# A change to a kernel

A Trainium2 kernel in Tile. Each change is traced through the code before it is run; then its result is given, and at the end why.

## The inputs

From the reference program:

~~~python
kernel_name = 'mk_adj_preln_d2_adj_512_5e125e'
~~~

The reference program's inputs, by name, type and shape:

~~~text
x: float32 [128, 128, 512]
adj: float32 [128, 128, 128]
L0_gnn_W1: float32 [1024, 512]
L0_gnn_b1: float32 [1024]
L0_gnn_gamma: float32 [1024]
L0_gnn_beta: float32 [1024]
L0_gnn_W2: float32 [512, 1024]
L0_gnn_b2: float32 [512]
L1_gnn_W: float32 [512, 1024]
~~~

## The kernel

This version passes the check below.

~~~python
from contextlib import ExitStack
import concourse.bass as bass
import concourse.tile as tile
from concourse import mybir
from concourse._compat import with_exitstack
FP = mybir.dt.float32
FR = mybir.dt.float32r
AF = mybir.ActivationFunctionType
ALU = mybir.AluOpType
AX = mybir.AxisListType
PSUM = bass.MemoryType.PSUM
DRAM = bass.MemoryType.DRAM
EPS_LN = 1e-5
EPS_DEG = 1e-6
TINY = 1.1754943508222875e-38
DOWN = 1.0 - 2.0**-13
ONE_UP = 1.0 + 2.0**-12
DOWN_12 = 2.0**-12
@with_exitstack
def gnn_kernel(
    ctx: ExitStack,
    tc: tile.TileContext,
    x: bass.AP,
    adj: bass.AP,
    w1t: bass.AP,
    b1: bass.AP,
    gamma: bass.AP,
    beta: bass.AP,
    w2t: bass.AP,
    b2: bass.AP,
    wt: bass.AP,
    out: bass.AP,
):
    nc = tc.nc
    N, C, D = x.shape
    DH = w1t.shape[1]
    P = 128
    B = 32
    Q = P // B
    KD, KH = D // P, DH // P
    assert C == P and D == 512 and DH == 2 * D
    ADD, SUB, MUL, MAX, AND = ALU.add, ALU.subtract, ALU.mult, ALU.max, ALU.bitwise_and
    copy = nc.scalar.activation
    HALVES = slice(0, 512), slice(512, 1024)
    const = ctx.enter_context(tc.tile_pool(name="const", bufs=1))
    left = ctx.enter_context(tc.tile_pool(name="left", bufs=1))
    pool = ctx.enter_context(tc.tile_pool(name="pool", bufs=1))
    dram = ctx.enter_context(tc.tile_pool(name="dram", bufs=3, space=DRAM))
    psum = ctx.enter_context(tc.tile_pool(name="psum", bufs=6, space=PSUM))
    def combine(eng, dst, a, b, op):
        width = 256 if eng is nc.gpsimd else dst.shape[1]
        for c in range(0, dst.shape[1], width):
            s = slice(c, c + width)
            eng.tensor_tensor(dst[:, s], a[:, s], b[:, s], op)
    FILL, FILL_DIFF = [], []
    def fill(columns, diff=False):
        (FILL_DIFF if diff else FILL).append(columns)
    def filled(t, todo):
        while todo:
            columns = todo.pop()
            while columns > 0:
                w = min(columns, 512)
                nc.tensor.matmul(t[:, :w], eps.to_broadcast([P, P]), eps.to_broadcast([P, w]),
                                 start=True, stop=True, skip_group_check=True)
                columns -= w
        return t
    def bank(name):
        return filled(psum.tile([P, 512], FP, tag="w", name=name), FILL)
    def small_bank(name):
        return filled(psum.tile([P, 512], FP, tag="n", name=name, bufs=2), FILL)
    done = set()
    def stage(f):
        def run(g, *a):
            key = f, g, *(v for v in a if type(v) is int)
            if 0 <= g < N and key not in done:
                done.add(key)
                f(g, *a)
        run.f = f
        return run
    SPARE = {}
    def place(p, shape, tag, name, g):
        at = SPARE_AT.get((g, name))
        if at is None:
            return p.tile(shape, FP, tag=tag, name=name)
        part, i = at
        if part not in SPARE:
            SPARE[part] = const.tile([P, 4, 512], FP, tag=part, name=part + "s")
        width = 1
        for v in shape[1:]:
            width *= v
        t = SPARE[part].rearrange("p k c -> p (k c)")[:, 512 * i : 512 * i + width]
        if len(shape) == 3:
            return t.rearrange("p (k c) -> p k c", c=shape[2])
        if len(shape) == 4:
            return t.rearrange("p (i k c) -> p i k c", i=shape[1], c=shape[3])
        return t
    D_, E_ = N - 2, N - 1
    SPARE_AT = {
        (E_, "nb"): ("w10d", 0), (E_, "nt"): ("w10d", 2),
        (E_, "nh"): ("w10h", 0), (E_, "nl"): ("w10h", 2), (E_, "nd"): ("w10l", 0), (D_, "hh"): ("w10l", 2), (D_, "hl"): ("w10l", 3),
        (D_, "hd"): ("w11h", 0), (E_, "hh"): ("w11h", 1), (E_, "hl"): ("w11h", 2), (E_, "hd"): ("w11h", 3),
        (D_, "bh"): ("w11l", 0), (D_, "bl"): ("w11l", 1), (D_, "bd"): ("w11l", 2),
        (E_, "g"): ("w11d", 0), (E_, "h3"): ("w11d", 1), (D_, "gb_t"): ("w11d", 2), (E_, "o"): ("w11d", 3),
    }
    b1_bc = const.tile([P, DH], FP, name="b1_bc")
    b2_bc = const.tile([P, D], FP, name="b2_bc")
    c0 = const.tile([P, D], FP, name="c0")
    gb = const.tile([P, 2, KH], FP, name="gb")
    eps = const.tile([P, 1], FP, name="eps")
    eps_root = const.tile([P, 1], FP, name="eps_root")
    nc.vector.memset(eps, EPS_LN)
    class Half:
        def __init__(self, name):
            self.name = name
            self.raw = const.tile([P, KD, 512], FP, tag=name + "d", name=name + "r")
            self.h, self.l = (const.tile([P, KD, 512], FP, tag=name + m, name=name + m).bitcast(FR)
                              for m in "hl")
            self.d = None
        def high(self, i):
            c = slice(2 * i, 2 * i + 2)
            copy(self.h[:, c], self.raw[:, c], AF.Copy, scale=DOWN / 4096.0)
        def low(self, i):
            c = slice(2 * i, 2 * i + 2)
            nc.vector.scalar_tensor_tensor(self.l[:, c], self.h[:, c], -4096.0, self.raw[:, c], MUL, ADD)
        def rest(self, i, eng=None):
            if self.d is None:
                self.d = const.tile([P, KD, 512], FP, tag=self.name + "d", name=self.name + "d").bitcast(FR)
            if eng:
                if eng is nc.gpsimd:
                    for k in (2 * i, 2 * i + 1):
                        combine(eng, self.d[:, k], self.l[:, k], self.h[:, k], SUB)
                    return
                c = slice(2 * i, 2 * i + 2)
                eng.tensor_tensor(self.d[:, c], self.l[:, c], self.h[:, c], SUB)
                return
            for k in (2 * i, 2 * i + 1):
                b = bank("wd")
                nc.tensor.matmul(b, UNIT[0], self.l[:, k], start=True, stop=False)
                nc.tensor.matmul(b, UNIT[1], self.h[:, k], start=False, stop=True)
                copy(self.d[:, k], b, AF.Copy)
    w1, w2, w3 = ([Half(f"w{n}{i}") for i in range(2)] for n in (1, 2, 3))
    UNIT = []
    def unit():
        t = pool.tile([P, 3, P], FP, tag="anp", name="unit").bitcast(FR)
        zero = pool.tile([P, P], FP, tag="ant", name="zero")
        nc.gpsimd.memset(zero, 0.0)
        for i, v in enumerate((1.0, -1.0)):
            nc.gpsimd.affine_select(out=t[:, i], in_=zero, compare_op=ALU.not_equal, fill=v, base=0,
                                    pattern=[[-1, P]], channel_multiplier=1)
            UNIT.append(t[:, i])
    def load_w1(half, i):
        src = w1t.rearrange("(k p) h -> p k h", p=P)
        c = slice(2 * i, 2 * i + 2)
        nc.sync.dma_start(out=w1[half].raw[:, c], in_=src[:, c, HALVES[half]])
    def load_w2(half):
        src = w2t.rearrange("(j k a) o -> j a k o", j=Q, a=B)
        for j in range(Q):
            nc.sync.dma_start(out=w2[half].raw[B * j : B * (j + 1)],
                              in_=src[j, :, KD * half : KD * (half + 1)])
    def load_w3(half):
        src = wt.rearrange("(n j k a) o -> n j a k o", n=2, j=Q, a=B)
        for j in range(Q):
            nc.sync.dma_start(out=w3[half].raw[B * j : B * (j + 1)], in_=src[1 - half, j])
    def scale_w2(k, eng):
        t = w2[k // KD].raw[:, k % KD]
        if eng is nc.scalar:
            copy(t, t, AF.Copy, scale=vector_of(1, k))
        else:
            eng.tensor_scalar(t, t, vector_of(1, k), None, MUL)
    def load_bias(dst, src):
        nc.sync.dma_start(out=dst, in_=src.partition_broadcast(P))
    def load_affine():
        for j in range(Q):
            for i, v in enumerate((beta, gamma)):
                nc.gpsimd.dma_start(
                    out=gb[B * j : B * (j + 1), i].rearrange("a (l m) -> a l m", m=2),
                    in_=v.rearrange("(l a) (j m) -> j a l m", a=B, j=Q)[j])
    def vector_of(i, k):
        c = 2 * (k % 4) + k // 4
        return gb[:, i, c : c + 1]
    BETA = []
    def beta_row(k):
        if not BETA:
            BETA.append(bank("pc"))
        nc.tensor.matmul(BETA[0], vector_of(0, k).to_broadcast([P, P]), w2[k // KD].raw[:, k % KD],
                         start=(k == 0), stop=(k == KH - 1))
    def beta_out():
        nc.vector.tensor_scalar(c0, BETA[0], DOWN_12, None, MUL)
    X, ADJ, ADJB, ANT = {}, {}, {}, {}
    def load_blocks(dst, src, queue=nc.sync):
        for j in range(Q):
            queue.dma_start(
                out=dst[B * j : B * (j + 1)].rearrange("b (i a) -> b i a", a=B),
                in_=src.rearrange("(i b) (j a) -> j b i a", b=B, a=B)[j],
            )
    @stage
    def load_x(g):
        X[g] = pool.tile([P, D], FP, tag="x", name="x_t", bufs=6)
        nc.sync.dma_start(out=X[g], in_=x[g])
    @stage
    def load_adj(g):
        ADJ[g] = pool.tile([P, P], FP, tag="adj", name="adj_t")
        nc.sync.dma_start(out=ADJ[g], in_=adj[g])
    @stage
    def load_adjb(g, queue=nc.sync):
        ADJB[g] = pool.tile([P, P], FP, tag="adjb", name="adjb", bufs=2)
        load_blocks(ADJB[g], adj[g], queue)
    STATS = {}
    def sums(key, src, junk, width, func=AF.Identity):
        STATS[key] = t = pool.tile([P, 8], FP, tag=f"st{key[0]}", name="st", bufs=2)
        copy(junk, src, func, accum_out=t[:, 0:1])
        copy(t[:, 1:2], t[:, 0:1], AF.Copy, scale=-1.0 / width)
    def spread(key, src, junk, width):
        t = STATS[key]
        copy(junk, src, AF.Square, bias=t[:, 1:2], accum_out=t[:, 2:3])
        copy(t[:, 3:4], t[:, 2:3], AF.Sqrt, bias=eps, scale=1.0 / width)
    @stage
    def scales(g, kind):
        t = STATS[kind, g]
        nc.vector.reciprocal(t[:, 4:5], t[:, 3:4])
        nc.vector.tensor_tensor(t[:, 5:6], t[:, 1:2], t[:, 4:5], MUL)
    def normalise(key, dst, src, func):
        t = STATS.pop(key)
        copy(dst, src, func, bias=t[:, 5:6], scale=t[:, 4:5])
    SB, HT, S, DN, H0, Z, PZ, SPLIT = ({} for _ in range(8))
    @stage
    def mean_operator(g):
        a = ADJ.pop(g)
        deg = pool.tile([P, 1], FP, tag="deg", name="deg", bufs=2)
        nc.vector.tensor_reduce(deg, a, AX.X, ADD)
        nc.vector.tensor_scalar(deg, deg, EPS_DEG, 1.0 / 4096.0, MAX, MUL)
        nc.vector.reciprocal(deg, deg)
        nc.vector.tensor_scalar(a, a, deg, None, MUL)
        ADJ[g] = a
    @stage
    def mean_out(g):
        ANT[g] = trip_out(ADJ.pop(g), "an")
    @stage
    def mean_in(g):
        d = ANT[g]
        ANT[g] = pool.tile([P, P], FP, tag="anb", name="anb")
        load_blocks(ANT[g], d)
    @stage
    def mean_transpose(g):
        anb = ANT[g]
        full = pool.tile([P, P], FP, tag="ant", name="ant")
        nc.vector.transpose(full, anb)
        parts = place(pool, [P, 3, P], "anp", "anp", g).bitcast(FR)
        ANT[g] = h, l, d = [parts[:, i] for i in range(3)]
        copy(h, full, AF.Copy, scale=DOWN / 4096.0)
        def rest():
            nc.vector.scalar_tensor_tensor(l, h, -4096.0, full, MUL, ADD)
            nc.vector.scalar_tensor_tensor(d, h, -4097.0, full, MUL, ADD)
        SPLIT["an", g] = rest
    @stage
    def mean_rest(g):
        SPLIT.pop(("an", g))()
    @stage
    def incidence(g):
        HT[g] = at = pool.tile([P, P], FP, tag="ht", name="adjt")
        nc.vector.transpose(at, ADJB.pop(g))
        SB[g] = sb = pool.tile([P, P + 1], FP, tag="sb", name="sb")
        nc.vector.tensor_scalar(sb[:, P : P + 1], at[:, 0:1], DOWN_12, None, MUL)
        cnt = pool.tile([P, 1], FP, tag="cnt", name="cnt", bufs=2)
        nc.vector.tensor_scalar(at, at, 0.0, None, ALU.not_equal, ADD, accum_out=cnt)
        nc.vector.tensor_scalar(cnt, cnt, 1.0, None, MAX)
        nc.vector.reciprocal(cnt, cnt)
        nc.vector.tensor_scalar(sb[:, :P], at, cnt, None, MUL)
    @stage
    def node_matrix(g):
        ps = small_bank("ps_s")
        nc.tensor.matmul(ps[:, : P + 1], HT.pop(g), SB.pop(g), start=True, stop=True)
        s = pool.tile([P, P + 1], FP, tag="s", name="s", bufs=4)
        copy(s, ps[:, : P + 1], AF.Copy)
        S[g] = s[:, :P]
        DN[g] = s[:, P : P + 1]
    @stage
    def node_scale(g):
        inv = pool.tile([P, 1], FP, tag="inv", name="inv", bufs=2)
        w = DN[g]
        nc.vector.tensor_scalar(inv, w, TINY, None, MAX)
        nc.vector.reciprocal(inv, inv)
        DN[g] = dn = pool.tile([P, 2], FP, tag="dinv", name="dinv", bufs=6)
        nc.vector.scalar_tensor_tensor(dn[:, 0:1], w, 0.0, inv, ALU.is_gt, MUL)
        nc.vector.tensor_scalar(dn[:, 1:2], dn[:, 0:1], ONE_UP, None, MUL)
    @stage
    def x_sums(g, tag="B"):
        H0[g] = pool.tile([P, D], FP, tag=tag, name="h0")
        sums((1, g), X[g], H0[g], D)
    @stage
    def x_spread(g):
        spread((1, g), X[g], H0[g], D)
    @stage
    def x_norm(g):
        normalise((1, g), H0[g], X[g], AF.Relu)
    @stage
    def residual(g, eng=nc.gpsimd):
        combine(eng, X[g], X[g], H0[g], ADD)
        combine(eng, X[g], X[g], b2_bc, ADD)
    @stage
    def conv1_nodes(g):
        PZ[g] = z = small_bank("pz")
        for k in range(KD):
            nc.tensor.matmul(z[:, k * P : (k + 1) * P], H0[g][:, k * P : (k + 1) * P], S[g],
                             start=True, stop=True)
    @stage
    def conv1_high(g, early=False):
        if early:
            z = [left.tile([P, KD, P], FP, tag=f"h{i}", name="z") for i in (1, 2, 3)]
        else:
            z = left.tile([P, 3, KD, P], FP, tag="z", name="z")
            z = [z[:, i] for i in range(3)]
        z = [v.bitcast(FR) for v in z]
        h, l, d = (v.rearrange("p k c -> p (k c)") for v in z)
        pz = PZ.pop(g)
        copy(h, pz, AF.Copy, scale=DOWN)
        Z[g] = [lambda k, v=v: v[:, k, :] for v in z]
        def low():
            nc.vector.tensor_tensor(l, pz, h, SUB)
        def rest():
            nc.vector.scalar_tensor_tensor(d, h, ONE_UP, pz, MUL, SUB)
        PZ[g] = low, rest
    @stage
    def conv1_low(g):
        PZ[g][0]()
    @stage
    def conv1_rest(g):
        PZ.pop(g)[1]()
    def product(left, halves, main, name):
        kk = KD * len(halves)
        def right(m, k):
            return getattr(halves[k // KD], "hld"[m])[:, k % KD, :]
        pm, pd = bank(name + "m"), bank(name + "d")
        for i in range(2):
            for k in range(kk):
                nc.tensor.matmul(pm, left[i](k), right(i, k), start=(i == 0 and k == 0),
                                 stop=(i == 1 and k == kk - 1))
        main(pm)
        filled(pd, FILL_DIFF)
        for k in range(kk):
            nc.tensor.matmul(pd, left[2](k), right(2, k), start=(k == 0),
                             stop=(k == kk - 1), skip_group_check=True)
        return pd
    R, PR, NT, N_LEFT, G, PG, PY, H3, H3T, H_LEFT, GB, PB, OP = ({} for _ in range(13))
    @stage
    def conv1_weights(g, half):
        PR[g, half] = product(Z[g], w1[half : half + 1], lambda pm: PY.update({(g, half): pm}), "r")
    @stage
    def conv1_main(g, half):
        if half == 0:
            R[g] = pool.tile([P, DH], FP, tag="r", name="r")
        copy(R[g][:, HALVES[half]], PY.pop((g, half)), AF.Copy, scale=DN[g][:, 1:2])
    @stage
    def conv1_out(g, half):
        r, dn = R[g][:, HALVES[half]], DN[g]
        nc.vector.scalar_tensor_tensor(r, PR.pop((g, half)), dn[:, 0:1], r, MUL, ADD)
    @stage
    def conv1_bias(g, half, eng=nc.gpsimd):
        r = R[g][:, HALVES[half]]
        combine(eng, r, r, b1_bc[:, HALVES[half]], ADD)
    @stage
    def inner_sums(g):
        sums((2, g), R[g], R[g], DH, AF.Relu)
    @stage
    def inner_spread(g):
        spread((2, g), R[g], pool.tile([P, DH], mybir.dt.bfloat16, tag="junk", name="junk"), DH)
    @stage
    def inner_norm(g):
        normalise((2, g), R[g], R[g], AF.Identity)
    def trip_out(src, name):
        d = dram.tile(list(src.shape), FP, tag=name + "d", name=name + "_scratch")
        nc.sync.dma_start(out=d, in_=src)
        return d
    def trip_in(d, tag, name, g):
        width = d.shape[1]
        t = place(left if tag == "t2" else pool, [P, Q, width // P, B], tag, name + "b", g)
        for j in range(Q):
            nc.sync.dma_start(out=t[B * j : B * (j + 1)].rearrange("b i k a -> b i (k a)"),
                              in_=d.rearrange("(i b) (j e) -> j b i e", b=B, j=Q)[j])
        return t
    def turned(t, tag, name, g):
        nt = place(left, [P, t.shape[2], P], tag, name + "t", g)
        nc.vector.transpose(nt.rearrange("p k (i b) -> p k i b", b=B),
                            t.rearrange("p i k a -> p k i a"))
        return nt
    @stage
    def inner_out(g):
        NT[g] = trip_out(R.pop(g), "n")
    @stage
    def inner_in(g):
        NT[g] = trip_in(NT[g], "t2", "n", g)
    def split_high(key, a, tags):
        h, l, d = ([list(a.shape), tag, key[0] + m] for tag, m in zip(tags, "hld"))
        def part(shape, tag, name):
            return place(left, shape, tag, name, key[1]).bitcast(FR)
        h = part(*h)
        copy(h, a, AF.Copy, scale=DOWN)
        def low(eng=nc.gpsimd):
            SPLIT[key] = part(*l)
            combine(eng, *(v.rearrange("p k c -> p (k c)") if len(v.shape) > 2 else v for v in (SPLIT[key], a, h)), SUB)
        def rest():
            low = SPLIT.pop(key)
            t = part(*d)
            nc.vector.scalar_tensor_tensor(t, h, 2.0**-12, low, MUL, SUB)
            return [lambda k, v=v: v[:, k] for v in (h, low, t)] if len(a.shape) > 2 else (h, low, t)
        return low, rest
    @stage
    def inner_turn(g):
        NT[g] = turned(NT[g], "t1", "n", g)
    @stage
    def inner_high(g):
        NT[g] = split_high(("n", g), NT[g], ("t3", "t2", "t1"))
    @stage
    def inner_low(g, *eng):
        NT[g][0](*eng)
    @stage
    def inner_rest(g):
        N_LEFT[g] = NT.pop(g)[1]()
    def turned_now(key, src, tags, stages):
        done.update((v.f, key[1]) for v in stages)
        k = src.shape[1] // P
        h, l = (place(left, [P, k, P], tag, key[0] + m, key[1]).bitcast(FR) for tag, m in zip(tags, "hl"))
        for i in range(0, k, 4):
            b = bank("pt")
            for n in range(4):
                nc.tensor.transpose(b[:, n * P : (n + 1) * P], src[:, (i + n) * P : (i + n + 1) * P], TURN[0])
            t = b.rearrange("p (n c) -> p n c", n=4)
            copy(h[:, i : i + 4], t, AF.Copy, scale=DOWN)
            nc.vector.tensor_tensor(l[:, i : i + 4], t, h[:, i : i + 4], SUB)
        def rest():
            d = place(left, [P, k, P], tags[2], key[0] + "d", key[1]).bitcast(FR)
            nc.vector.scalar_tensor_tensor(d, h, 2.0**-12, l, MUL, SUB)
            return [lambda n, v=v: v[:, n] for v in (h, l, d)]
        return None, rest
    TURN = []
    def turn_unit():
        t = pool.tile([P, P], FP, tag="ht", name="unit")
        nc.gpsimd.memset(t, 0.0)
        nc.gpsimd.affine_select(out=t, in_=t, compare_op=ALU.not_equal, fill=1.0, base=0,
                                pattern=[[-1, P]], channel_multiplier=1)
        TURN[:] = [t]
    def layer1_norm_now(g):
        done.add((layer1_norm.f, g))
        t = STATS.pop((3, g))
        copy(H3[g].rearrange("c (k j a) -> c j k a", j=Q, a=B), X[g].rearrange("c (j k a) -> c j k a", j=Q, a=B),
             AF.Relu, bias=t[:, 5:6], scale=t[:, 4:5])
    def layer1_now(g):
        H3T[g] = turned_now(("h", g), H3.pop(g), ("h2", "h3", "h1"),
                            (layer1_trip_out, layer1_trip_in, layer1_turn, layer1_high, layer1_low))
    @stage
    def conv2_weights(g):
        PG[g] = product(N_LEFT.pop(g), w2, lambda pm: PY.update({g: pm}), "g")
    @stage
    def conv2_main(g):
        G[g] = t = place(pool, [P, D], "A", "g", g)
        copy(t, PY.pop(g), AF.Copy, scale=ONE_UP)
    @stage
    def conv2_weights_out(g):
        nc.vector.tensor_tensor(G[g], PG.pop(g), G[g], ADD)
    @stage
    def conv2_bias(g, eng=nc.gpsimd):
        combine(eng, G[g], G[g], c0, ADD)
    @stage
    def conv2_nodes(g):
        PY[g] = py = small_bank("py")
        nc.tensor.matmul(py, S.pop(g), G.pop(g), start=True, stop=True)
    @stage
    def conv2_out(g):
        nc.vector.scalar_tensor_tensor(X[g], PY.pop(g), DN.pop(g)[:, 0:1], X[g], MUL, ADD)
    @stage
    def layer1_sums(g):
        H3[g] = place(pool, [P, D], "A", "h3", g)
        sums((3, g), X[g], H3[g], D)
    @stage
    def layer1_spread(g):
        spread((3, g), X[g], H3[g], D)
    @stage
    def layer1_norm(g):
        normalise((3, g), H3[g], X[g], AF.Relu)
    @stage
    def layer1_trip_out(g):
        H3T[g] = trip_out(H3.pop(g), "h")
    @stage
    def layer1_trip_in(g):
        H3T[g] = trip_in(H3T[g], "hbt", "h", g)
    @stage
    def layer1_turn(g):
        H3T[g] = turned(H3T[g], "h1", "h", g)
    @stage
    def layer1_high(g):
        H3T[g] = split_high(("h", g), H3T[g], ("h2", "h3", "h1"))
    @stage
    def layer1_low(g, *eng):
        H3T[g][0](*eng)
    @stage
    def layer1_rest(g):
        H_LEFT[g] = H3T.pop(g)[1]()
    @stage
    def layer1_mean(g):
        PB[g] = product(H_LEFT[g], w3[:1], lambda pm: PY.update({("b", g): pm}), "b")
    @stage
    def layer1_mean_main(g):
        GB[g] = t = place(pool, [P, D], "hbt", "gb_t", g)
        copy(t, PY.pop(("b", g)), AF.Copy, scale=ONE_UP)
    @stage
    def layer1_mean_out(g):
        nc.vector.tensor_tensor(GB[g], PB.pop(g), GB[g], ADD)
    @stage
    def layer1_mean_high(g):
        GB[g] = split_high(("b", g), GB[g], ("h2", "h3", "h1"))
    @stage
    def layer1_mean_low(g, *eng):
        GB[g][0](*eng)
    @stage
    def layer1_mean_rest(g):
        GB[g] = GB[g][1]()
    @stage
    def layer1_self(g):
        OP[g] = product(H_LEFT.pop(g), w3[1:], lambda pm: PY.update({("o", g): pm}), "a")
    @stage
    def layer1_self_main(g):
        o = place(pool, [P, D], "junk", "o", g)
        copy(o, PY.pop(("o", g)), AF.Copy, scale=4096.0 * ONE_UP)
        OP[g] = o, OP[g]
    @stage
    def aggregate(g):
        for i, (left, right) in enumerate(zip(ANT.pop(g), GB.pop(g))):
            nc.tensor.matmul(OP[g] if i == 2 else PY["o", g], left, right, start=False, stop=i > 0,
                             skip_group_check=True)
    @stage
    def layer1_self_out(g):
        o, pd = OP[g]
        nc.vector.scalar_tensor_tensor(o, pd, 4096.0, o, MUL, ADD)
    @stage
    def finish(g):
        o = OP.pop(g)[0]
        nc.vector.scalar_tensor_tensor(o, o, 0.0, X.pop(g), MAX, ADD)
        nc.sync.dma_start(out=out[g], in_=o)
    def step(s):
        layer1_self_main(s - 4)
        conv2_bias(s - 2)
        layer1_high(s - 3)
        x_norm(s + 1)
        node_matrix(s + 1)
        conv2_nodes(s - 2)
        layer1_self_out(s - 4)
        mean_out(s - 3)
        inner_out(s - 1)
        inner_in(s - 1)
        finish(s - 4)
        layer1_low(s - 3)
        load_x(s + 2)
        mean_in(s - 3)
        load_adjb(s + 3)
        conv1_main(s, 0)
        conv2_out(s - 2)
        conv1_nodes(s + 1)
        conv1_weights(s, 1)
        load_adj(s - 2)
        layer1_sums(s - 2)
        layer1_spread(s - 2)
        layer1_rest(s - 3)
        conv1_out(s, 0)
        conv1_main(s, 1)
        layer1_mean(s - 3)
        inner_turn(s - 1)
        scales(s - 2, 3)
        layer1_self(s - 3)
        conv1_high(s + 1)
        conv1_out(s, 1)
        residual(s + 1)
        inner_high(s - 1)
        layer1_norm(s - 2)
        layer1_mean_main(s - 3)
        conv1_low(s + 1)
        conv1_bias(s, 0)
        mean_transpose(s - 3)
        conv1_bias(s, 1)
        inner_low(s - 1)
        layer1_mean_out(s - 3)
        layer1_trip_out(s - 2)
        inner_sums(s)
        layer1_mean_high(s - 3)
        conv1_rest(s + 1)
        mean_operator(s - 2)
        node_scale(s + 1)
        inner_spread(s)
        scales(s, 2)
        inner_rest(s - 1)
        conv2_weights(s - 1)
        layer1_mean_low(s - 3)
        mean_rest(s - 3)
        layer1_mean_rest(s - 3)
        incidence(s + 2)
        aggregate(s - 3)
        conv1_weights(s + 1, 0)
        x_sums(s + 2)
        inner_norm(s)
        x_spread(s + 2)
        conv2_main(s - 1)
        layer1_trip_in(s - 2)
        conv2_weights_out(s - 1)
        layer1_turn(s - 2)
        scales(s + 2, 1)
    def head():
        copy(eps_root, eps, AF.Sqrt)
        load_x(0)
        load_adjb(2)
        load_w1(0, 0)
        load_w1(0, 1)
        load_w1(1, 0)
        load_w1(1, 1)
        load_affine()
        unit()
        load_adjb(0, nc.scalar)
        load_adjb(1)
        load_x(1)
        x_sums(0)
        load_adj(0)
        x_spread(0)
        scales(0, 1)
        load_w2(0)
        load_w2(1)
        load_bias(b2_bc, b2)
        x_norm(0)
        w1[0].high(0)
        w1[0].high(1)
        load_x(2)
        incidence(0)
        w1[0].low(0)
        fill(2944)
        node_matrix(0)
        conv1_nodes(0)
        w1[0].low(1)
        w1[1].high(0)
        conv1_high(0)
        w1[1].high(1)
        w1[0].rest(0, nc.vector)
        load_bias(b1_bc, b1)
        conv1_low(0)
        conv1_rest(0)
        x_sums(1, "A")
        x_spread(1)
        node_scale(0)
        w1[0].rest(1, nc.vector)
        scales(1, 1)
        w1[1].low(1)
        fill(512)
        x_norm(1)
        incidence(1)
        w1[1].low(0)
        conv1_weights(0, 0)
        conv1_main(0, 0)
        beta_row(0)
        scale_w2(0, nc.scalar)
        node_matrix(1)
        beta_row(1)
        scale_w2(1, nc.scalar)
        w1[1].rest(0, nc.vector)
        w1[1].rest(1, nc.vector)
        w2[0].high(0)
        conv1_nodes(1)
        conv1_high(1, True)
        conv1_weights(0, 1)
        conv1_low(1)
        conv1_rest(1)
        beta_row(2)
        beta_row(3)
        conv1_main(0, 1)
        conv1_out(0, 0)
        scale_w2(2, nc.vector)
        load_adjb(3)
        scale_w2(3, nc.vector)
        conv1_weights(1, 0)
        conv1_bias(0, 0, nc.vector)
        w2[0].high(1)
        conv1_out(0, 1)
        conv1_bias(0, 1, nc.vector)
        beta_row(4)
        load_w3(1)
        load_w3(0)
        beta_row(5)
        beta_row(6)
        node_scale(1)
        residual(0)
        beta_row(7)
        inner_sums(0)
        conv1_weights(1, 1)
        w2[0].low(1)
        inner_spread(0)
        scale_w2(5, nc.vector)
        scale_w2(4, nc.vector)
        scales(0, 2)
        scale_w2(6, nc.vector)
        x_sums(2)
        scale_w2(7, nc.vector)
        w2[0].low(0)
        incidence(2)
        fill(256)
        inner_norm(0)
        inner_out(0)
        x_spread(2)
        scales(2, 1)
        w2[1].high(0)
        w2[1].low(0)
        node_matrix(2)
        x_norm(2)
        node_scale(2)
        w2[1].high(1)
        load_adjb(4)
        fill(384)
        conv1_nodes(2)
        conv1_main(1, 0)
        conv1_main(1, 1)
        conv1_high(2)
        w2[0].rest(1)
        conv1_low(2)
        conv1_rest(2)
        beta_out()
        inner_in(0)
        inner_turn(0)
        residual(1)
        conv1_out(1, 0)
        w3[0].high(0)
        fill(512)
        load_x(3)
        conv1_out(1, 1)
        w2[1].low(1)
        load_x(4)
        conv1_bias(1, 0, nc.vector)
        inner_high(0)
        conv1_weights(2, 0)
        conv1_bias(1, 1, nc.vector)
        conv1_weights(2, 1)
        inner_low(0, nc.vector)
        w2[0].rest(0)
        inner_sums(1)
        inner_spread(1)
        x_sums(3)
        w2[1].rest(0, nc.vector)
        scales(1, 2)
        inner_norm(1)
        inner_out(1)
        inner_rest(0)
        load_adjb(5)
        w3[0].high(1)
        w2[1].rest(1, nc.vector)
        incidence(3)
        conv2_weights(0)
        x_spread(3)
        fill(256)
        node_matrix(3)
        scales(3, 1)
        x_norm(3)
        residual(2)
        node_scale(3)
        conv2_main(0)
        conv1_main(2, 0)
        conv2_weights_out(0)
        conv1_nodes(3)
        conv2_bias(0, nc.vector)
        fill(384)
        conv2_nodes(0)
        conv1_high(3, True)
        fill(384)
        conv1_low(3)
        conv1_rest(3)
        conv2_out(0)
        conv1_weights(3, 0)
        conv1_main(2, 1)
        conv1_out(2, 0)
        conv1_bias(2, 0, nc.vector)
        layer1_sums(0)
        layer1_spread(0)
        inner_in(1)
        inner_turn(1)
        conv1_out(2, 1)
        inner_high(1)
        scales(0, 3)
        inner_low(1, nc.vector)
        inner_rest(1)
        layer1_norm(0)
        w3[1].high(0)
        conv2_weights(1)
        layer1_trip_out(0)
        mean_operator(0)
        conv1_bias(2, 1, nc.vector)
        inner_sums(2)
        inner_spread(2)
        w3[0].low(1)
        scales(2, 2)
        conv2_main(1)
        inner_norm(2)
        conv2_weights_out(1)
        conv2_bias(1, nc.vector)
        inner_out(2)
        mean_out(0)
        w3[1].low(0)
        fill(1024)
        conv2_nodes(1)
        w3[0].low(0)
        conv1_weights(3, 1)
        layer1_trip_in(0)
        w3[1].high(1)
        mean_in(0)
        residual(3)
        load_adj(1)
        x_sums(4)
        x_spread(4)
        scales(4, 1)
        x_norm(4)
        incidence(4)
        conv2_out(1)
        layer1_turn(0)
        w3[1].low(1)
        layer1_high(0)
        fill(384)
        node_matrix(4)
        node_scale(4)
        inner_in(2)
        w3[0].rest(0, nc.vector)
        layer1_low(0, nc.vector)
        w3[0].rest(1)
        layer1_rest(0)
        w3[1].rest(0)
        w3[1].rest(1)
        load_adjb(6)
        load_x(5)
        mean_transpose(0)
    def tail():
        a, b, c, d, e = range(N - 5, N)
        layer1_self_main(a)
        inner_out(d)
        turn_unit()
        layer1_high(b)
        conv2_bias(c, nc.vector)
        conv2_nodes(c)
        mean_out(b)
        inner_in(d)
        layer1_self_out(a)
        layer1_low(b, nc.vector)
        conv1_main(e, 0)
        finish(a)
        conv1_weights(e, 1)
        conv2_out(c)
        layer1_sums(c)
        layer1_spread(c)
        load_adj(c)
        layer1_rest(b)
        inner_turn(d)
        conv1_out(e, 0)
        conv1_main(e, 1)
        inner_high(d)
        layer1_mean(b)
        scales(c, 3)
        layer1_self(b)
        conv1_out(e, 1)
        mean_in(b)
        conv1_bias(e, 0, nc.vector)
        layer1_mean_main(b)
        mean_transpose(b)
        layer1_norm(c)
        conv1_bias(e, 1, nc.vector)
        inner_low(d, nc.vector)
        layer1_mean_out(b)
        mean_operator(c)
        inner_sums(e)
        layer1_mean_high(b)
        inner_spread(e)
        layer1_mean_low(b, nc.vector)
        scales(e, 2)
        inner_rest(d)
        inner_norm(e)
        conv2_weights(d)
        mean_rest(b)
        layer1_trip_out(c)
        layer1_mean_rest(b)
        conv2_main(d)
        aggregate(b)
        layer1_trip_in(c)
        conv2_weights_out(d)
        layer1_self_main(b)
        layer1_turn(c)
        layer1_high(c)
        fill(512)
        conv2_bias(d, nc.vector)
        inner_out(e)
        conv2_nodes(d)
        layer1_self_out(b)
        mean_out(c)
        inner_in(e)
        mean_in(c)
        layer1_low(c, nc.vector)
        conv2_out(d)
        load_adj(d)
        layer1_rest(c)
        layer1_sums(d)
        layer1_spread(d)
        layer1_mean(c)
        inner_turn(e)
        finish(b)
        scales(d, 3)
        inner_high(e)
        layer1_self(c)
        layer1_norm(d)
        mean_transpose(c)
        layer1_mean_main(c)
        layer1_trip_out(d)
        layer1_mean_out(c)
        mean_operator(d)
        layer1_mean_high(c)
        inner_low(e)
        inner_rest(e)
        mean_rest(c)
        layer1_mean_low(c, nc.vector)
        conv2_weights(e)
        layer1_mean_rest(c)
        conv2_main(e)
        mean_out(d)
        conv2_weights_out(e)
        layer1_trip_in(d)
        aggregate(c)
        layer1_turn(d)
        layer1_self_main(c)
        layer1_high(d)
        conv2_bias(e)
        fill(640)
        layer1_low(d)
        conv2_nodes(e)
        layer1_self_out(c)
        mean_in(d)
        conv2_out(e)
        layer1_rest(d)
        load_adj(e)
        layer1_mean(d)
        layer1_sums(e)
        finish(c)
        layer1_spread(e)
        layer1_mean_main(d)
        layer1_self(d)
        scales(e, 3)
        mean_transpose(d)
        layer1_mean_out(d)
        layer1_mean_high(d)
        mean_rest(d)
        layer1_norm_now(e)
        layer1_mean_low(d, nc.vector)
        layer1_mean_rest(d)
        aggregate(d)
        mean_operator(e)
        layer1_self_main(d)
        mean_out(e)
        mean_in(e)
        layer1_now(e)
        layer1_self_out(d)
        fill(1408)
        layer1_rest(e)
        layer1_mean(e)
        finish(d)
        layer1_mean_main(e)
        layer1_mean_out(e)
        mean_transpose(e)
        layer1_self(e)
        mean_rest(e)
        layer1_mean_high(e)
        layer1_mean_low(e, nc.vector)
        layer1_mean_rest(e)
        aggregate(e)
        layer1_self_main(e)
        layer1_self_out(e)
        finish(e)
    with tc.manual_schedule():
        head()
        for s in range(-4, N - 1):
            step(s)
        tail()
_OUT = ((128, 128, 512), "float32")
def kernel(x, adj, L0_gnn_W1, L0_gnn_b1, L0_gnn_gamma, L0_gnn_beta, L0_gnn_W2, L0_gnn_b2, L1_gnn_W):
    import numpy as np
    import concourse.bacc as bacc
    from concourse.bass_utils import run_bass_kernel_spmd
    given = {
        "x": np.asarray(x),
        "adj": np.asarray(adj),
        "w1t": np.asarray(L0_gnn_W1).T,
        "b1": np.asarray(L0_gnn_b1),
        "gamma": np.asarray(L0_gnn_gamma).reshape(-1, 128).T,
        "beta": np.asarray(L0_gnn_beta).reshape(-1, 128).T,
        "w2t": np.asarray(L0_gnn_W2).T,
        "b2": np.asarray(L0_gnn_b2),
        "wt": np.asarray(L1_gnn_W).T,
    }
    nc = bacc.Bacc("TRN2", target_bir_lowering=False, num_devices=1)
    arrays, args = {}, []
    for name, a in given.items():
        a = np.ascontiguousarray(a)
        arrays[f"in_{name}_dram"] = a
        args.append(nc.dram_tensor(f"in_{name}_dram", a.shape, mybir.dt.from_np(a.dtype), kind="ExternalInput").ap())
    shape, dtype = _OUT
    args.append(nc.dram_tensor("out_dram", shape, mybir.dt.from_np(np.dtype(dtype)), kind="ExternalOutput").ap())
    with tile.TileContext(nc) as tc:
        gnn_kernel(tc, *args)
    r = run_bass_kernel_spmd(nc, [arrays], core_ids=[0])
    return r.results[0]["out_dram"]
~~~

## The check

Each version is built for the chip and then run in the instruction-level simulator with its race detector on. The run must end, and the outputs must be finite and agree with the reference within bounds. A version can fail by a data race, a semaphore race, a deadlock, NaN or inf, wrong values, a read of memory that it has not written, or a refusal by the build. The simulator fills memory that was never written with NaN and refuses most reads of bytes that still belong to an earlier tile. Tile gives a tile its slot at its first write; tiles of one tag take their slots in the order in which the code first writes them, while other ready work may be reordered; a deadlock over slots is found when the kernel is built.

## Change 1, to the kernel above

~~~diff
--- before.py
+++ after.py
@@ -96,6 +96,7 @@
         return t
     D_, E_ = N - 2, N - 1
     SPARE_AT = {
+        (1, "r"): ("w30h", 0), (2, "r"): ("w30l", 0),
         (E_, "nb"): ("w10d", 0), (E_, "nt"): ("w10d", 2),
         (E_, "nh"): ("w10h", 0), (E_, "nl"): ("w10h", 2), (E_, "nd"): ("w10l", 0), (D_, "hh"): ("w10l", 2), (D_, "hl"): ("w10l", 3),
         (D_, "hd"): ("w11h", 0), (E_, "hh"): ("w11h", 1), (E_, "hl"): ("w11h", 2), (E_, "hd"): ("w11h", 3),
@@ -113,18 +114,20 @@
         def __init__(self, name):
             self.name = name
             self.raw = const.tile([P, KD, 512], FP, tag=name + "d", name=name + "r")
-            self.h, self.l = (const.tile([P, KD, 512], FP, tag=name + m, name=name + m).bitcast(FR)
-                              for m in "hl")
-            self.d = None
+            self.h = self.l = self.d = None
+        def part(self, m):
+            if getattr(self, m) is None:
+                t = const.tile([P, KD, 512], FP, tag=self.name + m, name=self.name + m).bitcast(FR)
+                setattr(self, m, t)
+            return getattr(self, m)
         def high(self, i):
             c = slice(2 * i, 2 * i + 2)
-            copy(self.h[:, c], self.raw[:, c], AF.Copy, scale=DOWN / 4096.0)
+            copy(self.part("h")[:, c], self.raw[:, c], AF.Copy, scale=DOWN / 4096.0)
         def low(self, i):
             c = slice(2 * i, 2 * i + 2)
-            nc.vector.scalar_tensor_tensor(self.l[:, c], self.h[:, c], -4096.0, self.raw[:, c], MUL, ADD)
+            nc.vector.scalar_tensor_tensor(self.part("l")[:, c], self.h[:, c], -4096.0, self.raw[:, c], MUL, ADD)
         def rest(self, i, eng=None):
-            if self.d is None:
-                self.d = const.tile([P, KD, 512], FP, tag=self.name + "d", name=self.name + "d").bitcast(FR)
+            self.part("d")
             if eng:
                 if eng is nc.gpsimd:
                     for k in (2 * i, 2 * i + 1):
@@ -348,7 +351,7 @@
     @stage
     def conv1_main(g, half):
         if half == 0:
-            R[g] = pool.tile([P, DH], FP, tag="r", name="r")
+            R[g] = place(pool, [P, DH], "r", "r", g)
         copy(R[g][:, HALVES[half]], PY.pop((g, half)), AF.Copy, scale=DN[g][:, 1:2])
     @stage
     def conv1_out(g, half):
@@ -721,7 +724,6 @@
         inner_turn(0)
         residual(1)
         conv1_out(1, 0)
-        w3[0].high(0)
         fill(512)
         load_x(3)
         conv1_out(1, 1)
@@ -743,7 +745,6 @@
         inner_out(1)
         inner_rest(0)
         load_adjb(5)
-        w3[0].high(1)
         w2[1].rest(1, nc.vector)
         incidence(3)
         conv2_weights(0)
@@ -780,28 +781,35 @@
         inner_low(1, nc.vector)
         inner_rest(1)
         layer1_norm(0)
-        w3[1].high(0)
         conv2_weights(1)
         layer1_trip_out(0)
         mean_operator(0)
         conv1_bias(2, 1, nc.vector)
         inner_sums(2)
         inner_spread(2)
-        w3[0].low(1)
         scales(2, 2)
         conv2_main(1)
         inner_norm(2)
         conv2_weights_out(1)
         conv2_bias(1, nc.vector)
         inner_out(2)
+        w3[0].high(0)
+        w3[0].high(1)
+        w3[1].high(0)
+        w3[1].high(1)
+        w3[0].low(1)
+        w3[1].low(0)
+        w3[0].low(0)
+        w3[1].low(1)
+        w3[0].rest(0, nc.vector)
+        w3[0].rest(1)
+        w3[1].rest(0)
+        w3[1].rest(1)
         mean_out(0)
-        w3[1].low(0)
         fill(1024)
         conv2_nodes(1)
-        w3[0].low(0)
         conv1_weights(3, 1)
         layer1_trip_in(0)
-        w3[1].high(1)
         mean_in(0)
         residual(3)
         load_adj(1)
@@ -812,23 +820,141 @@
         incidence(4)
         conv2_out(1)
         layer1_turn(0)
-        w3[1].low(1)
         layer1_high(0)
         fill(384)
         node_matrix(4)
         node_scale(4)
         inner_in(2)
-        w3[0].rest(0, nc.vector)
         layer1_low(0, nc.vector)
-        w3[0].rest(1)
         layer1_rest(0)
-        w3[1].rest(0)
-        w3[1].rest(1)
         load_adjb(6)
         load_x(5)
         mean_transpose(0)
     def tail():
-        a, b, c, d, e = range(N - 5, N)
+        y, z, a, b, c, d, e = range(N - 7, N)
+        layer1_self_main(y)
+        conv2_bias(a)
+        layer1_high(z)
+        x_norm(d)
+        node_matrix(d)
+        conv2_nodes(a)
+        layer1_self_out(y)
+        mean_out(z)
+        inner_out(b)
+        inner_in(b)
+        finish(y)
+        layer1_low(z)
+        load_x(e)
+        mean_in(z)
+        conv1_main(c, 0)
+        conv2_out(a)
+        conv1_nodes(d)
+        conv1_weights(c, 1)
+        load_adj(a)
+        layer1_sums(a)
+        layer1_spread(a)
+        layer1_rest(z)
+        conv1_out(c, 0)
+        conv1_main(c, 1)
+        layer1_mean(z)
+        inner_turn(b)
+        scales(a, 3)
+        layer1_self(z)
+        conv1_high(d)
+        conv1_out(c, 1)
+        residual(d)
+        inner_high(b)
+        layer1_norm(a)
+        layer1_mean_main(z)
+        conv1_low(d)
+        conv1_bias(c, 0)
+        mean_transpose(z)
+        conv1_bias(c, 1)
+        inner_low(b)
+        layer1_mean_out(z)
+        layer1_trip_out(a)
+        inner_sums(c)
+        layer1_mean_high(z)
+        conv1_rest(d)
+        mean_operator(a)
+        node_scale(d)
+        inner_spread(c)
+        scales(c, 2)
+        inner_rest(b)
+        conv2_weights(b)
+        layer1_mean_low(z)
+        mean_rest(z)
+        layer1_mean_rest(z)
+        incidence(e)
+        aggregate(z)
+        conv1_weights(d, 0)
+        x_sums(e)
+        inner_norm(c)
+        x_spread(e)
+        conv2_main(b)
+        layer1_trip_in(a)
+        conv2_weights_out(b)
+        layer1_turn(a)
+        scales(e, 1)
+        layer1_self_main(z)
+        conv2_bias(b)
+        layer1_high(a)
+        x_norm(e)
+        node_matrix(e)
+        conv2_nodes(b)
+        layer1_self_out(z)
+        mean_out(a)
+        inner_out(c)
+        inner_in(c)
+        finish(z)
+        layer1_low(a)
+        mean_in(a)
+        conv1_main(d, 0)
+        conv2_out(b)
+        conv1_nodes(e)
+        conv1_weights(d, 1)
+        load_adj(b)
+        layer1_sums(b)
+        layer1_spread(b)
+        layer1_rest(a)
+        conv1_out(d, 0)
+        conv1_main(d, 1)
+        layer1_mean(a)
+        inner_turn(c)
+        scales(b, 3)
+        layer1_self(a)
+        conv1_high(e)
+        conv1_out(d, 1)
+        residual(e)
+        inner_high(c)
+        layer1_norm(b)
+        layer1_mean_main(a)
+        conv1_low(e)
+        conv1_bias(d, 0)
+        mean_transpose(a)
+        conv1_bias(d, 1)
+        inner_low(c)
+        layer1_mean_out(a)
+        layer1_trip_out(b)
+        inner_sums(d)
+        layer1_mean_high(a)
+        conv1_rest(e)
+        mean_operator(b)
+        node_scale(e)
+        inner_spread(d)
+        scales(d, 2)
+        inner_rest(c)
+        conv2_weights(c)
+        layer1_mean_low(a)
+        mean_rest(a)
+        layer1_mean_rest(a)
+        aggregate(a)
+        conv1_weights(e, 0)
+        inner_norm(d)
+        conv2_main(c)
+        layer1_trip_in(b)
+        conv2_weights_out(c)
+        layer1_turn(b)
         layer1_self_main(a)
         inner_out(d)
         turn_unit()
@@ -971,7 +1097,7 @@
         finish(e)
     with tc.manual_schedule():
         head()
-        for s in range(-4, N - 1):
+        for s in range(3, N - 3):
             step(s)
         tail()
 _OUT = ((128, 128, 512), "float32")
~~~

### Trace

**Step 1. Hunks in order.**
- `SPARE_AT` gains `(1, "r")` in part `w30h` and `(2, "r")` in part `w30l`, both at index 0.
- `Half` now creates `h`, `l` and `d` lazily through `part(m)`. Tags and shapes stay `[P, KD, 512]` under `name + m`.
- `conv1_main` takes `R[g]` from `place(pool, [P, DH], "r", "r", g)` instead of `pool.tile`.
- In `head`, the w3 calls `high`, `low` and `rest` are gathered into one block after `inner_out(2)`. This touches tags `w30h/l/d` and `w31h/l/d`, and PSUM tag `w` through `bank("wd")`.
- `tail` unpacks seven graphs and starts with a long list of added stage calls.
- The main loop goes from `range(-4, N - 1)` to `range(3, N - 3)`.

**Step 2. Do the skipped steps -4..2 lose work?** Stages out of range, or already in `done`, do nothing, so the question is whether `head` covers everything those steps would have run.
- Steps -4 to 0 name graphs 0..3 only in early stages, for example `load_adjb(3)`, `x_sums(2)`, `conv1_weights(1, 0)` and `inner_norm(0)`. Each of these stands in `head`.
- Step 1 would call `load_x(3)`, `load_adjb(4)`, `conv1_main(1, *)`, `conv1_weights(2, 0)`, `incidence(3)`, `conv2_weights(0)`, `conv2_main(0)` and `conv2_weights_out(0)`. All are present.
- Step 2 would call `load_x(4)`, `load_adjb(5)`, `conv2_nodes(0)`, `conv2_out(0)`, `load_adj(0)`, `mean_operator(0)`, `layer1_trip_out(0)`, `layer1_trip_in(0)`, `layer1_turn(0)`, `conv1_weights(3, 0)`, `conv2_main(1)`, `incidence(4)`, `x_spread(4)` and `scales(4, 1)`. All are present, and `conv1_bias(2, 0)` and `conv1_bias(2, 1)` are both there too.

Those seven steps were empty.

**Step 3. Do the expanded steps match 125 and 126?** With N = 128 the last loop trip is now s = 124. The tail has y=121, z=122, a=123, b=124, c=125, d=126, e=127.
- For s = 125: s-4=y, s-3=z, s-2=a, s-1=b, s=c, s+1=d, s+2=e, and s+3=128 is out of range. The list opens with `layer1_self_main(y)`, `conv2_bias(a)`, `layer1_high(z)`, `x_norm(d)`. It includes `load_x(e)`, omits `load_adjb`, and closes with `layer1_turn(a)`, `scales(e, 1)`. Call by call it equals `step`, with engines left at their defaults as in `step`.
- For s = 126 every index moves by one. `load_x(128)`, `incidence(128)`, `x_sums(128)`, `x_spread(128)` and `scales(128, 1)` are void and absent. The rest runs from `layer1_self_main(z)` to `layer1_turn(b)` and agrees.

The old tail then follows with the same a..e, so the stream outside `head` is unchanged.

**Step 4. Is `R[1]` legal and well-formed in `w30h`?** `place` builds `[P, 4, 512]` FP, flattens it to 2048 columns and takes columns 0..1023, since width is DH = 1024. That is 4 KiB inside an 8 KiB slot that already existed, so no space is added. The result is a 2-D access pattern. `R[g][:, HALVES[half]]`, `combine`, `sums`, `normalise` and `trip_out` (which needs `src.shape` = [128, 1024]) all accept it. Both halves are written by `conv1_main(1, 0)` and `conv1_main(1, 1)` before `inner_sums(1)` reads the whole width, so no unwritten byte is read.

**Step 5. Could a w3 tile and `R[1]` or `R[2]` claim the same slot at once?** Tag `w30h` has one slot.
- The spare tile's first write is `conv1_main(1, 0)`, and its last access is the DMA in `inner_out(1)`.
- `w3[0].h` comes into being only at `self.part("h")[:, c]` inside `w3[0].high(0)`, now placed after `inner_out(2)`.
- The old early `w3[0].high(0)` before `fill(512)` and the later `w3[0].high(1)` are deleted.
- For `w30l`, the spare tile is first written at `conv1_main(2, 0)` and last read by `inner_out(2)`. `w3[0].low(1)` follows that line.

First writes and last uses are disjoint in code order. The new write only waits for a DMA that was issued earlier.

**Step 6. Can that wait close a cycle?** Vector's `w3[0].low(1)` waits for the `inner_out(2)` DMA on the sync queue. That DMA needs `inner_norm(2)` on Scalar, and everything queued before it on sync stands earlier in the code. `w3[0].high(0)` likewise needs only `inner_out(1)`. Every wait points backward. Tag `r` is now used by `R[0]` and then `R[3]`; `conv1_main(3, 0)` comes in step 3, long after `inner_out(0)`.

**Step 7. Is the order within the w3 block sound?** `rest` puts `d` on tag `w30d`, the slot of `raw`.
- All readers of `raw` are `high` and `low`. The block runs four `high`, then four `low`, then `rest`, so no later read of `raw` exists.
- `low` reads `self.h` and `rest` reads `self.h` and `self.l`, each set by then.
- `product` reads `h`, `l` and `d` by `getattr`. The first w3 user is `layer1_mean(0)` in step 3, after the block.
- For w1 and w2 the same holds: `w1[0].high` stands before `low`, and both before `conv1_weights(0, 0)`.

`load_w3` is issued much earlier, so `raw` has data.

**Step 8. UNIT and PSUM slots.** `rest` without an engine multiplies by `UNIT`, whose tile holds tag `anp`. The next `anp` tile is written by `mean_transpose(0)`, still after the block. The six `wd` banks come while `rm` and `rd` of `conv1_weights(3, 0)` are live. `gm` and `gd` of graph 1 were consumed by `conv2_main(1)` and `conv2_weights_out(1)`, so four of the six `w` slots are free.

Would a strict rotation of slots block here? Previously `conv1_weights(3, 1)` also ran first, leaving four banks live, and six `wd` banks then passed through two slots. A rotation would have hit the live `rm` there too, so allocation is from free slots, and the new pressure is lower. `FILL` is empty at the block; `fill(1024)` comes after it and is still taken by `conv2_nodes(1)`.

**Step 9. Each `wd` group.** Its first matmul has `start=True` and fills a whole bank, its second accumulates, and the Scalar copy follows. By the Trainium skill's PSUM page, `first_mm` clears the bits of that bank only. The two matmuls share one bank, so no other group's bits are lost, and Tile orders the copy.

**Step 10. Weighing.** No fault was found. Arithmetic is untouched; only place and time move. The riskiest new access is `R[2]` in `w30l` against `w3[0].low(1)`. It is closed by `inner_out(2)` standing before the w3 block, so before the first write of the `w30l` weight tile in `w3[0].low(1)`. The forecast is a pass.

Verdict before the run: it passes the check (chance of passing: 93 in 100).

### Result

The version passed the check.

## Why change 1 passed

A near version deadlocked:

~~~text
DeadlockException: Deadlock detected!
Tile w30h_428 (needed by I-429, InstActivation from kernel.py::125) is waiting for a slot of tag 'w30h' (without tag= or offset=, a tile's tag is its name) of pool 'const' (bufs=1); all of that tag's slots are held by w30hs_399.
If the tiles on a line above must be live at the same time, raise bufs= for their tag or give some of them another tag.
  line 1127, in kernel: with tile.TileContext(nc) as tc:
~~~

From that version to this one:

~~~diff
--- before.py
+++ after.py
@@ -97,5 +97,5 @@
     D_, E_ = N - 2, N - 1
     SPARE_AT = {
-        (1, "r"): ("w30h", 0), (2, "r"): ("w30l", 0), (3, "r"): ("w31h", 0),
+        (1, "r"): ("w30h", 0), (2, "r"): ("w30l", 0),
         (E_, "nb"): ("w10d", 0), (E_, "nt"): ("w10d", 2),
         (E_, "nh"): ("w10h", 0), (E_, "nl"): ("w10h", 2), (E_, "nd"): ("w10l", 0), (D_, "hh"): ("w10l", 2), (D_, "hl"): ("w10l", 3),
@@ -725,5 +725,4 @@
         residual(1)
         conv1_out(1, 0)
-        w3[0].high(0)
         fill(512)
         load_x(3)
@@ -747,5 +746,4 @@
         inner_rest(0)
         load_adjb(5)
-        w3[0].high(1)
         w2[1].rest(1, nc.vector)
         incidence(3)
@@ -784,5 +782,4 @@
         inner_rest(1)
         layer1_norm(0)
-        w3[1].high(0)
         conv2_weights(1)
         layer1_trip_out(0)
@@ -791,5 +788,4 @@
         inner_sums(2)
         inner_spread(2)
-        w3[0].low(1)
         scales(2, 2)
         conv2_main(1)
@@ -798,12 +794,21 @@
         conv2_bias(1, nc.vector)
         inner_out(2)
+        w3[0].high(0)
+        w3[0].high(1)
+        w3[1].high(0)
+        w3[1].high(1)
+        w3[0].low(1)
+        w3[1].low(0)
+        w3[0].low(0)
+        w3[1].low(1)
+        w3[0].rest(0, nc.vector)
+        w3[0].rest(1)
+        w3[1].rest(0)
+        w3[1].rest(1)
         mean_out(0)
-        w3[1].low(0)
         fill(1024)
         conv2_nodes(1)
-        w3[0].low(0)
         conv1_weights(3, 1)
         layer1_trip_in(0)
-        w3[1].high(1)
         mean_in(0)
         residual(3)
@@ -816,5 +821,4 @@
         conv2_out(1)
         layer1_turn(0)
-        w3[1].low(1)
         layer1_high(0)
         fill(384)
@@ -822,10 +826,6 @@
         node_scale(4)
         inner_in(2)
-        w3[0].rest(0, nc.vector)
         layer1_low(0, nc.vector)
-        w3[0].rest(1)
         layer1_rest(0)
-        w3[1].rest(0)
-        w3[1].rest(1)
         load_adjb(6)
         load_x(5)
~~~

The rule comes from the code and the message: `const` has `bufs=1`, so the spare tile and the weight tile of one tag cannot be live together.

`R[1]` lies in the spare tile of `w30h`, first written by `conv1_main(1, 0)` and last read by `inner_out(1)`. `R[2]` lies in that of `w30l`, from `conv1_main(2, 0)` to `inner_out(2)`. Here `w3[0].high(0)` and `w3[0].low(1)`, the first writes of the weight tiles, stand only in the block after `inner_out(2)`, so every wait points backward.

The near version kept `w3[0].high(0)` right after `conv1_out(1, 0)`, before `inner_out(1)`. Its message names exactly this: an activation needs `w30h_428` while `w30hs_399` holds the slot. Under `manual_schedule` the later readers of `R[1]`, such as `inner_sums(1)` on the same engine, likely stand behind that activation.

Two more cycles in that version, not run: `w3[0].low(1)` stood before `inner_out(2)`. `(3, "r")` asked for `w31h` in step 3, after `w3[1].high(0)` had taken the slot that `layer1_self` reads to the end. The build stopped, so nothing reached a chip.

The trace in hindsight. The forecast was right. Step 5 decided it: first writes and last uses of `w30h` and `w30l` are disjoint in code order. Two steps contain false words. Step 6, "needs only `inner_out(1)`": `w3[0].high(0)` also reads `raw`, so it needs the `load_w3(0)` DMAs; they are issued earlier, and the wait still points backward. Step 7, "For w1 and w2 the same holds": `raw` of w2 is also read by `beta_row` and `scale_w2`, which all precede the `rest` calls of w2. Recounted and right: seven skipped steps, 4 KiB in an 8 KiB slot, six `wd` banks. The pass settles step 8's doubt about slots for those banks. Step 8 inferred the builder's slot choice from the earlier order.

To carry over. When a temporary borrows the slot of a later tile in a `bufs=1` pool under a manual schedule, check that the temporary's last reader stands before the later tile's first write, for each tag borrowed.
